# A change to a kernel

A Trainium2 kernel in raw Bass. Each change is traced through the code before it is run; then its result is given, and at the end why.

## The reference

~~~python
import numpy as np
import jax
import jax.numpy as jnp
def _softmax(x, axis=-1):
    return jax.nn.softmax(x, axis=axis)
def _gelu(x):
    return jax.nn.gelu(x, approximate=True)
def _silu(x):
    return jax.nn.silu(x)
def _sigmoid(x):
    return jax.nn.sigmoid(x)
def _layernorm(x, axis=-1, eps=1e-05):
    m = jnp.mean(x, axis=axis, keepdims=True)
    v = jnp.var(x, axis=axis, keepdims=True)
    return (x - m) / jnp.sqrt(v + eps)
def _scatter_add(tgt, idx, src, axis=0):
    return tgt.at[idx].add(src)
def _segment_sum(src, seg, n):
    return jax.ops.segment_sum(src, seg, n)
kernel_name = 'mk_adaln_d1_jaxref_r4_d05638'
def setup_inputs(seed: int=0):
    np.random.seed(seed)
    _w = jnp.asarray
    def _L0_attn_setup():
        import jax, jax.numpy as jnp
        import numpy as np
        import math
        N_HEAD = 16
        EPS = 1e-06
        def _phi(x, omega):
            m = omega.shape[1]
            proj = jnp.einsum('bhtd,dm->bhtm', x, omega)
            norm_sq_half = 0.5 * jnp.sum(x * x, axis=-1, keepdims=True)
            return jnp.exp(proj - norm_sq_half) / math.sqrt(m)
        key = jax.random.key(seed)
        ks = jax.random.split(key, 4)
        B, T, C = (2, 256, 256)
        d_h, m = (C // N_HEAD, 128)
        x = jax.random.normal(ks[0], (B, T, C), dtype=jnp.float32)
        W_attn = jax.random.normal(ks[1], (C, 3 * C), dtype=jnp.float32) * (1.0 / math.sqrt(C))
        b_attn = jnp.zeros((3 * C,), dtype=jnp.float32)
        W_proj = jax.random.normal(ks[2], (C, C), dtype=jnp.float32) * (1.0 / math.sqrt(C))
        b_proj = jnp.zeros((C,), dtype=jnp.float32)
        omega = jax.random.normal(ks[3], (d_h, m), dtype=jnp.float32)
        return {'x': x, 'W_attn': W_attn, 'b_attn': b_attn, 'W_proj': W_proj, 'b_proj': b_proj, 'omega': omega}
    _L0_attn_in = _L0_attn_setup()
    def _L0_ffn_setup():
        import jax, jax.numpy as jnp
        import numpy as np
        TOP_K = 2
        key = jax.random.key(seed)
        ks = jax.random.split(key, 7)
        B_, S, D, F, E, R = (2, 512, 256, 1024, 4, 4)
        x = jax.random.normal(ks[0], (B_, S, D), dtype=jnp.float32)
        Wg = jax.random.normal(ks[1], (E, D), dtype=jnp.float32) * (1.0 / np.sqrt(D))
        bg = jnp.zeros((E,), dtype=jnp.float32)
        Wi = jax.random.normal(ks[2], (F, D), dtype=jnp.float32) * (1.0 / np.sqrt(D))
        Wo = jax.random.normal(ks[3], (D, F), dtype=jnp.float32) * (1.0 / np.sqrt(F))
        A = jax.random.normal(ks[4], (E, R, D), dtype=jnp.float32) * (1.0 / np.sqrt(D))
        Bm = jax.random.normal(ks[5], (E, F, R), dtype=jnp.float32) * 0.01
        return {'x': x, 'Wg': Wg, 'bg': bg, 'Wi': Wi, 'Wo': Wo, 'A': A, 'B': Bm}
    _L0_ffn_in = _L0_ffn_setup()
    _L0_c = _w((lambda *s: np.random.randn(*s).astype(np.float32) * 0.05)(2, 256))
    _L0_wmod = _w((lambda *s: np.random.randn(*s).astype(np.float32) * 0.05)(256, 6 * 256) * 256 ** (-0.5))
    _d = {'L0_attn_x': _L0_attn_in['x'], 'L0_attn_W_attn': _L0_attn_in['W_attn'], 'L0_attn_b_attn': _L0_attn_in['b_attn'], 'L0_attn_W_proj': _L0_attn_in['W_proj'], 'L0_attn_b_proj': _L0_attn_in['b_proj'], 'L0_attn_omega': _L0_attn_in['omega'], 'L0_ffn_Wg': _L0_ffn_in['Wg'], 'L0_ffn_bg': _L0_ffn_in['bg'], 'L0_ffn_Wi': _L0_ffn_in['Wi'], 'L0_ffn_Wo': _L0_ffn_in['Wo'], 'L0_ffn_A': _L0_ffn_in['A'], 'L0_ffn_B': _L0_ffn_in['B'], 'L0_c': _L0_c, 'L0_wmod': _L0_wmod}
    _x0 = _d['L0_attn_x']
    _d['L0_attn_x'] = jax.random.normal(jax.random.fold_in(jax.random.key(seed), 1), (2, 2048, 256), dtype=_x0.dtype)
    del _x0
    return _d
def reference(L0_attn_x, L0_attn_W_attn, L0_attn_b_attn, L0_attn_W_proj, L0_attn_b_proj, L0_attn_omega, L0_ffn_Wg, L0_ffn_bg, L0_ffn_Wi, L0_ffn_Wo, L0_ffn_A, L0_ffn_B, L0_c, L0_wmod):
    def _L0_attn_ref(x, W_attn, b_attn, W_proj, b_proj, omega):
        import jax, jax.numpy as jnp
        import numpy as np
        import math
        N_HEAD = 16
        EPS = 1e-06
        def _phi(x, omega):
            m = omega.shape[1]
            proj = jnp.einsum('bhtd,dm->bhtm', x, omega)
            norm_sq_half = 0.5 * jnp.sum(x * x, axis=-1, keepdims=True)
            return jnp.exp(proj - norm_sq_half) / math.sqrt(m)
        B, T, C = x.shape
        nh = N_HEAD
        d_h = C // nh
        qkv = x @ W_attn + b_attn
        q, k, v = jnp.split(qkv, 3, axis=-1)
        q = q.reshape(B, T, nh, d_h).transpose(0, 2, 1, 3)
        k = k.reshape(B, T, nh, d_h).transpose(0, 2, 1, 3)
        v = v.reshape(B, T, nh, d_h).transpose(0, 2, 1, 3)
        scale = 1.0 / math.sqrt(d_h)
        q = q * scale
        k = k * scale
        phi_q = _phi(q, omega)
        phi_k = _phi(k, omega)
        kv = phi_k[..., :, None] * v[..., None, :]
        S = jnp.cumsum(kv, axis=2)
        Z = jnp.cumsum(phi_k, axis=2)
        num = jnp.einsum('bhtm,bhtmd->bhtd', phi_q, S)
        den = jnp.einsum('bhtm,bhtm->bht', phi_q, Z)[..., None] + EPS
        y = num / den
        y = y.transpose(0, 2, 1, 3).reshape(B, T, C)
        return y @ W_proj + b_proj
    def _L0_ffn_ref(x, Wg, bg, Wi, Wo, A, B):
        import jax, jax.numpy as jnp
        import numpy as np
        TOP_K = 2
        E = Wg.shape[0]
        logits = jnp.einsum('bsd,ed->bse', x, Wg) + bg
        scores = jax.nn.softmax(logits, axis=-1)
        topv, topi = jax.lax.top_k(scores, TOP_K)
        w = jnp.sum(jax.nn.one_hot(topi, E, dtype=x.dtype) * topv[..., None], axis=-2)
        base = jnp.einsum('bsd,fd->bsf', x, Wi)
        lora_low = jnp.einsum('bsd,erd->bser', x, A)
        lora = jnp.einsum('bser,efr->bsef', lora_low, B)
        h = jax.nn.relu(base[:, :, None, :] + lora)
        expert_out = jnp.einsum('bsef,df->bsed', h, Wo)
        out = jnp.einsum('bse,bsed->bsd', w, expert_out)
        return out
    x = L0_attn_x
    mod = (_silu(L0_c) @ L0_wmod).reshape(L0_c.shape[0], 6, 1, -1)
    sa, ca, ga, sb, cb, gb = (mod[:, 0], mod[:, 1], mod[:, 2], mod[:, 3], mod[:, 4], mod[:, 5])
    ga = (2 * (ga >= 0) - 1) * jnp.maximum(jnp.abs(ga), 0.25)
    gb = (2 * (gb >= 0) - 1) * jnp.maximum(jnp.abs(gb), 0.25)
    h = _layernorm(x, axis=-1) * (1 + ca) + sa
    x = x + ga * _L0_attn_ref(h, L0_attn_W_attn, L0_attn_b_attn, L0_attn_W_proj, L0_attn_b_proj, L0_attn_omega)
    h = _layernorm(x, axis=-1) * (1 + cb) + sb
    x = x + gb * _L0_ffn_ref(h, L0_ffn_Wg, L0_ffn_bg, L0_ffn_Wi, L0_ffn_Wo, L0_ffn_A, L0_ffn_B)
    return x
_drawn_inputs = setup_inputs
def setup_inputs(seed=0):
    import zlib
    import numpy as np
    out = dict(_drawn_inputs(seed))
    spreads = {'L0_attn_b_attn': (0.0, 0.1), 'L0_attn_b_proj': (0.0, 0.1), 'L0_ffn_bg': (0.0, 0.1)}
    factors = {}
    for name, (base, spread) in spreads.items():
        noise = np.random.default_rng([zlib.crc32(name.encode()), seed]).standard_normal(out[name].shape)
        drawn = base * np.exp(spread * noise) if base else spread * noise
        out[name] = jnp.asarray(drawn.astype(out[name].dtype))
    for name, factor in factors.items():
        out[name] = (out[name] * factor).astype(out[name].dtype)
    return out
~~~

## The kernel

This version passes the check below. Parts that the changes do not touch are left out, as marked.

~~~python
from contextlib import ExitStack
import concourse.bass as bass
from concourse import mybir
P = 128
B, SEQ, C = 2, 2048, 256
H, DH, M = 16, 16, 128
F, E, R = 1024, 4, 4
T = 512
NT = T // P
KT = C // P
FT = F // P
NB = B * SEQ // T
BLOCKS_PER_ROW = SEQ // T
PAIRS = H // 2
GROUP = 4
GROUPS = H // GROUP
VA = P // GROUP
PAIR_ROWS = 2 * DH
XROWS = 3 * PAIR_ROWS + 4
LORA = E * R
LROWS = 96
# ... lines 22 to 34 left out
class Signal:
    def __init__(self, sem, per):
        self.sem, self.per = sem, per
    def at(self, n, c):
        return n * self.per + c
def wait(eng, signal, n, c):
    eng.wait_ge(signal.sem, signal.at(n, c))
def build(nc, x, w_attn, b_attn, w_proj, b_proj, omega, wg, bg, wi, wo, lora_a, lora_b, cond, wmod,
          consts, norm_rows, out, parts_out, norms_out):
    ctx = ExitStack()
    with ctx:
        def sb(name, shape, dt=F32):
            return ctx.enter_context(nc.sbuf_tensor(name, shape, dt))
        def sig(name, per=0):
            return Signal(ctx.enter_context(nc.semaphore(name)), per)
        const = sb("const", [P, sum(CONSTS.values())])
        at, cols = 0, {}
        for name, width in CONSTS.items():
            cols[name] = const[:, at:at + width]
            at += width
# ... lines 55 to 61 stand in the diff
        omega_x = sb("omega_x", [XROWS, 2 * M], F32R)
        om_r, om_l = sb("om_r", [DH, M], F32R), sb("om_l", [DH, M], F32R)
        nrow_r = sb("nrow_r", [4, 2 * M], F32R)
        qk_bias = sb("qk_bias", [P, 4])
        v_bias = sb("v_bias", [P, C])
        bg_row = sb("bg_row", [P, E])
        neg_half, neg_one, eps = (sb(name, [P, NT]) for name in ("neg_half", "neg_one", "eps"))
        mod1 = sb("mod1", [P, B, 2 * KT])
        mod2 = sb("mod2", [P, B, 2 * C + 2 * KT])
        mod1_now = sb("mod1_now", [P, 2 * KT])
# ... lines 72 to 81 left out
        qk_r, qk_l = sb("qk_r", [P, 4, T], F32R), sb("qk_l", [P, 4, T], F32R)
        norm_r, norm_l = sb("norm_r", [P, T], F32R), sb("norm_l", [P, T], F32R)
        xq = sb("xq", [XROWS, 2, PAIRS, T], F32R)
        v_ones = sb("v_ones", [P, NT, H, VA])
        phq = sb("phq", [P, 2, GROUP, T])
# ... lines 87 to 99 stand in the diff
        rmax = sb("rmax", [P, 4, NT])
        ex, exo = sb("ex", [P, NT, E + 1]), sb("exo", [P, NT, E + 1])
        wsum, w1 = sb("wsum", [P, NT]), sb("w1", [P, NT])
# ... lines 103 to 108 stand in the diff
        wmod_raw = [flat(phq[:, k])[:, 0:6 * C] for k in range(KT)]
        wa_raw = [flat(phkT[:, k])[:, 0:3 * C] for k in range(KT)]
# ... lines 111 to 117 stand in the diff
        s_rep = tg[:].rearrange("p b n -> p (b n)")[:, 0:KT * B * P].rearrange("p (k b m) -> p k b m", k=KT, b=B)
        def bank(name):
            return ctx.enter_context(nc.psum_tensor(name, [P, 512], F32))
        ring = [bank(f"ring{i}") for i in range(4)]
        pa = [bank("pa0"), bank("pa1")]
        prod = ctx.enter_context(nc.psum_tensor("prod", [P, NT, 2, P], F32))
        pb = [prod[:, 2 * b:2 * b + 2].rearrange("p c k m -> p (c k m)") for b in range(2)]
        qk_bank = [pa[0], pa[1], ring[2], ring[3]]
        z_bank = [ring[0], ring[3], ring[1], ring[2]]
        score_bank = lambda q, a: (pa if q else pb)[a]
        proj_bank = lambda tile: pb[tile % 2] if tile < 2 * TILES else ring[tile % 4]
        ld_cond, ld_x, ld_const = sig("ld_cond"), sig("ld_x"), sig("ld_const")
        ld_mod, ld_attn, ld_late, ld_low = sig("ld_mod"), sig("ld_attn"), sig("ld_late"), sig("ld_low")
        om_parts, om_moved = sig("om_parts"), sig("om_moved")
        set_const, set_silu, set_wa, set_mod, set_gate = (sig("set_" + x) for x in ("const", "silu", "wa", "mod", "gate"))
        set_act, mods_ps, gates_ps, set_pool = sig("set_act"), sig("mods_ps"), sig("gates_ps"), sig("set_pool")
        wp_done = sig("wp_done")
        late_pe, late_vec, late_act = sig("late_pe"), sig("late_vec"), sig("late_act")
        x_loaded, tok_free = sig("x_loaded", 16), sig("tok_free", 1)
        ln1_vec, ln1_pool, hn_ready = sig("ln1_vec", 8), sig("ln1_pool", 4), sig("hn_ready", 4)
        hT_ps, hT_r, hT_parts = sig("hT_ps", 2), sig("hT_r", 4), sig("hT_parts", 2)
        qk_ps, qk_full, sq_ready = sig("qk_ps", 4), sig("qk_full", 4), sig("sq_ready", 4)
        qk_split = sig("qk_split", 4)
        norm_mm, norm_full, norm_split = sig("norm_mm", 1), sig("norm_full", 1), sig("norm_split", 1)
        qk_out = [sig("q_out", 2 * 16), sig("k_out", 2 * 16)]
        norm_out, moved = sig("norm_out", 2 * 16), sig("moved", 10 * 16)
        v_ps, v_done = sig("v_ps", 2), sig("v_done", 2)
# ... lines 145 to 150 left out
        mod2_set, mod1_set, mod2c_set = sig("mod2_set", 1), sig("mod1_set", 1), sig("mod2c_set", 1)
# ... lines 152 to 155 left out
        h2_ps = sig("h2_ps", 2)
        h2_full, h2_r, h2_parts = [sig("h2_full0", 1), sig("h2_full1", 1)], sig("h2_r", 2), sig("h2_parts", 2)
        lg_ps, lg_done, lt_ps = sig("lg_ps", 1), sig("lg_done", 1), sig("lt_ps", 1)
        low_split, low_masked = sig("low_split", 2), sig("low_masked", 2)
# ... lines 160 to 166 stand in the diff
        out_rows = out.rearrange("b (n t p) c -> (b n) p t c", p=P, t=NT)
        def block_rows(rows, n):
# ... lines 169 to 175 left out
        def _(sp):
            def move(dst, src):
                return sp.dma_start(dst.bitcast(F32), src.bitcast(F32))
            def load(signal, *pairs):
                for dst, src in pairs:
                    sp.dma_start(dst, src, allow_slow_non_contiguous=True).then_inc(signal.sem, 16)
            row_bc = lambda ap, w: ap.rearrange("(o c) -> o c", o=1).broadcast_to([P, w])
            load(ld_cond, *((cT[:, k, :], cond[:, k * P:(k + 1) * P].rearrange("b p -> p b")) for k in range(KT)))
            load(ld_x, (tok[:], x_rows[0]))
            load(ld_const, (const[:], consts))
            load(ld_mod, (wmod_raw[0], wmod[0:P, :]), (wmod_raw[1], wmod[P:C, :]))
            load(ld_attn, (om_f, omega), (nrow_f, norm_rows),
                 (wa_raw[0], w_attn[0:P, :]), (wa_raw[1], w_attn[P:C, :]),
                 (qk_bias[:], b_attn[0:2 * C].rearrange("(j p) -> p j", p=P)),
                 (v_bias[:], row_bc(b_attn[2 * C:3 * C], C)), (bp_row, row_bc(b_proj, C)),
                 (bg_row[:], row_bc(bg, E)))
            late = [(wi_raw[k].rearrange("p (t d) -> p t d", t=FT // 2),
# ... lines 193 to 197 left out
            for dst, src in late:
                sp.dma_start(dst, src).then_inc(ld_late.sem, 16)
# ... lines 200 to 202 left out
            for q in range(3):
                sp.dma_start(low_raw[32 * q:32 * q + LORA, :], a_rows).then_inc(ld_low.sem, 16)
            sp.dma_start(low_raw[LOGIT_ROW:LOGIT_ROW + E, :], wg).then_inc(ld_low.sem, 16)
            sp.wait_ge(om_parts.sem, 4)
            for a in range(2):
                for k, part in enumerate((om_r, om_l, om_r)):
                    row = k * PAIR_ROWS + a * DH
                    move(omega_x[row:row + DH, a * M:(a + 1) * M], part[:]).then_inc(om_moved.sem, 16)
            move(omega_x[3 * PAIR_ROWS:XROWS, :], nrow_r[:]).then_inc(om_moved.sem, 16)
            sp.sem_inc(out_done.sem, out_done.per)
            sp.sem_inc(scaled.sem, scaled.per)
            def front_moves(n):
                def out(kind):
                    tiles = slice(2 * kind, 2 * kind + 2)
                    wait(sp, qk_split, n, 2 * kind + 2)
                    for part, src in enumerate((qk_r, qk_l)):
                        sp.dma_start(parts_out[part, tiles].rearrange("j p t -> p j t"),
                                     src[:, tiles, :].bitcast(F32)).then_inc(qk_out[kind].sem, 16)
                def back(kind):
                    wait(sp, qk_out[kind], n, 32)
                    for k, part in enumerate((0, 0, 1)):
                        src = parts_out[part, 2 * kind:2 * kind + 2].rearrange("j (i r) t -> r (j i) t", r=PAIR_ROWS)
                        sp.dma_start(xq[k * PAIR_ROWS:(k + 1) * PAIR_ROWS, kind].bitcast(F32),
                                     src).then_inc(moved.sem, 16)
# ... lines 227 to 230 left out
                for part, src in enumerate((norm_r, norm_l)):
                    sp.dma_start(norms_out[part], src[:].bitcast(F32)).then_inc(norm_out.sem, 16)
                back(1)
                wait(sp, norm_out, n, 32)
                for part in range(2):
                    row = 3 * PAIR_ROWS + 2 * part
                    for a in range(2):
                        src = norms_out[part].rearrange("(j r) t -> r j t", r=VA)[a * GROUP:(a + 1) * GROUP]
# ... lines 239 to 241 left out
            def ffn_stores(n):
                dst = block_rows(out_rows, n)
                for b in range(2):
                    wait(sp, fin, n, b + 1)
                    sp.dma_start(dst[:, 2 * b:2 * b + 2, :],
                                 tg[:, b, :].rearrange("p (t c) -> p t c", t=2)).then_inc(out_done.sem, 16)
# ... lines 248 to 253 left out
                sp.dma_start(xr[:], block_rows(x_rows, i + 1)).then_inc(xr_loaded.sem, 16)
            ffn_stores(NB - 1)
# ... lines 256 to 269 stand in the diff
                            mm = pe.matmul(pa[0][:, col:col + B],
# ... lines 271 to 276 stand in the diff
                            mm = pe.matmul(dst[:, b * C:(b + 1) * C], s_rep[:, k, b, :],
                                           wmod_raw[k][:, which * C:(which + 1) * C],
                                           start=k == 0, stop=k == KT - 1)
                mm.then_inc(gates_ps.sem, 1)
            def transpose1(n):
                wait(pe, hn_ready, n, NT)
                for k in range(KT):
                    for t in range(NT):
                        mm = pe.transpose(ring[k][:, t * P:(t + 1) * P], tok[:, t, k * P:(k + 1) * P], ident)
# ... lines 286 to 300 left out
            def values(n):
                for t in range(NT):
                    dst = pb[t // 2][:, t % 2 * C:(t % 2 + 1) * C]
                    tt = slice(t * P, (t + 1) * P)
                    for k in range(KT):
                        mm = split3(dst, h_r[:, k, tt], h_l[:, k, tt],
                                    wa_r[:, k, 2 * C:3 * C], wa_l[:, k, 2 * C:3 * C], k == 0, k == KT - 1)
                    if t % 2:
# ... lines 309 to 315 stand in the diff
                        for t in range(4):
# ... lines 317 to 322 stand in the diff
                            f = (2 * q + t) * P
                            mm = pe.transpose((*pa, *pb)[q][:, (t * KT + k) * P:(t * KT + k + 1) * P],
# ... lines 325 to 343 stand in the diff
                    dst = proj_bank(tile)
                    if tile == 0:
                        wait(pe, moved, n, moved.per)
# ... lines 347 to 359 left out
            def scores(n, q, a):
# ... lines 361 to 368 left out
                for c in range(NT):
                    tt = slice(c * P, (c + 1) * P)
# ... lines 371 to 373 left out
            def products(n, gr):
                if gr == 0:
                    wait(pe, v_done, n, 2)
# ... lines 377 to 450 left out
            def projection(n, front_next):
                wait(pe, yT_done, n, KT)
                if front_next:
                    wait(pe, qk_split, n + 1, 2)
                row = n // BLOCKS_PER_ROW
                for t in range(NT):
                    dst = pa[t // 2][:, t % 2 * C:(t % 2 + 1) * C]
                    for k in range(KT):
                        w = wp_ga[:, row, k, :] if isinstance(n, int) else \
                            wp_ga[:, bass.ds(row, 1), k, :].rearrange("p o c -> p (o c)")
                        mm = pe.matmul(dst, yT[:, k, t * P:(t + 1) * P], w, start=k == 0, stop=k == KT - 1)
                    if t % 2:
                        mm.then_inc(prj_ps.sem, 1)
            def base(n, f, ks=range(KT)):
# ... lines 465 to 471 stand in the diff
            def ffn_head(n, front_next):
                for t in range(NT):
                    wait(pe, h2n_ready[t // 2], n, t % 2 + 1)
                    for k, dst in enumerate((ring[3], ring[1])):
# ... lines 476 to 505 left out
            def experts(n, front_next):
                tile = 0
                for f in range(FT + 3):
# ... lines 509 to 519 left out
                    if 1 <= f <= FT:
# ... lines 521 to 524 left out
                        pe.matmul(z_bank[(f - 1) % 4][:], lora_w[:, w], low2, start=False, stop=True,
                                  skip_group_check=True).then_inc(z2_ps.sem, 1)
                    if front_next:
                        if f == 1:
                            wait(pe, v_done, n + 1, 2)
                        for _ in range(AHEAD.get(f, 0)):
                            features(n + 1, tile // TILES, [tile % TILES])
                            tile += 1
                    if f >= 3:
# ... lines 534 to 560 stand in the diff
                y_transpose(n)
                if front_next:
# ... lines 563 to 576 left out
        def _(act):
            def setup():
                act.wait_ge(ld_cond.sem, 16 * KT)
                act.activation(sT[:], cT[:], ACT.Exp, scale=-1.0).then_inc(set_act.sem, 1)
                act.wait_ge(ld_attn.sem, 16 * ATTN_LOADS)
                act.activation(qk_bias[:], qk_bias[:], ACT.Copy, scale=Q_SCALE).then_inc(set_act.sem, 1)
            def front_hT(n):
                wait(act, mod1_set, n, 1)
                for k in range(KT):
                    wait(act, hT_ps, n, k + 1)
                    for dst in (h_f, h_r):
                        act.activation(dst[:, k, :], ring[k][:], ACT.Identity, bias=mod1_now[:, KT + k:KT + k + 1],
                                       scale=mod1_now[:, k:k + 1]).then_inc(hT_r.sem, 1)
# ... lines 590 to 595 left out
            def front_norm(n):
                wait(act, norm_mm, n, 1)
# ... lines 598 to 609 stand in the diff
                    wait(act, proj_ps, n, tile + 1)
                    slot = q // 2 % 2
                    if k >= 4:
                        c = 2 * (k - 4) * P
                        dst = am_phk[:, 1 + slot, 2 * (q % 2):2 * (q % 2) + 2, c:c + 2 * P]\
                            .rearrange("p a (c m) -> p c a m", c=2)
                        src = proj_bank(tile)[:].rearrange("p (c a m) -> p c a m", c=2, a=2)
                    else:
                        dst = (phq[:, slot, 2 * (q % 2) + k // 2, :], phkT[:, q % 2, k // 2, :])[k % 2]
                        src = proj_bank(tile)[:]
                    act.activation(dst, src, ACT.Exp).then_inc(exp_done.sem, 1)
            def attend(n, front_next):
                features(n, 2, range(TILES))
                for gr in range(GROUPS):
# ... lines 624 to 627 left out
                    act.activation(prod_sb[:, 0:2].rearrange("p c k m -> p (c k m)"), pb[0],
                                   ACT.Copy).then_inc(copied[0].sem, 1)
# ... lines 630 to 635 left out
            def y_copy(n):
                for k in range(KT):
                    wait(act, yT_ps, n, k + 1)
                    act.activation(yT[:, k, :], ring[k][:], ACT.Copy).then_inc(yT_done.sem, 1)
            def ffn(n, front_next):
# ... lines 641 to 648 left out
                for k in range(KT):
                    wait(act, h2_full[k], n, 1)
                    act.activation(h_r[:, k, :], h_f[:, k, :], ACT.Copy).then_inc(h2_r.sem, 1)
                wait(act, lg_ps, n, 1)
                act.activation(lg, ring[2][:], ACT.Copy).then_inc(lg_done.sem, 1)
                wait(act, rt, n, 10)
                act.activation(exo[:], ex[:], ACT.Exp).then_inc(rt_exp.sem, 1)
                tile = 0
                for f in range(FT + 3):
# ... lines 658 to 664 stand in the diff
                        act.activation(rho, pa[1][:], ACT.Copy).then_inc(rho_done.sem, 1)
                    for _ in range(AHEAD.get(f, 0) if front_next else 0):
# ... lines 667 to 693 left out
        def _(dve):
            def chain(signal):
                count = [0]
                def step(ins):
                    count[0] += 1
                    ins.then_inc(signal.sem, 1)
                    dve.wait_ge(signal.sem, count[0])
                return step
# ... lines 702 to 706 left out
            def setup_silu():
                step = chain(set_silu)
# ... lines 709 to 715 left out
            def setup_attention():
                dve.wait_ge(ld_attn.sem, 16 * ATTN_LOADS)
                dve.tensor_copy(om_r[:], om_f).then_inc(om_parts.sem, 1)
                dve.tensor_copy(nrow_r[:], nrow_f).then_inc(om_parts.sem, 1)
# ... lines 720 to 724 left out
                dve.tensor_tensor(om_l[:], om_f, om_r[:].bitcast(F32), ALU.subtract).then_inc(om_parts.sem, 1)
                dve.wait_ge(set_wa.sem, 2 * KT)
                for k in range(KT):
                    dve.scalar_tensor_tensor(wa_l[:, k, qk], wa_raw[k][:, qk], Q_SCALE, wa_r[:, k, qk].bitcast(F32),
# ... lines 729 to 750 stand in the diff
                    step(dve.tensor_scalar(tmp, tmp, 0.0, 2.0, ALU.is_ge, ALU.mult))
                    step(dve.scalar_tensor_tensor(gate, tmp, -1.0, gate, ALU.add, ALU.mult))
                step(dve.tensor_tensor(mod2[:, :, C:2 * C], ga_rows, over_tiles(bp_row, B), ALU.mult))
# ... lines 754 to 757 left out
            def normalize_apply(n, src, pool, ready):
                wait(dve, pool, n, 3)
                for t in range(NT if src is tok else 2):
                    dve.tensor_scalar(tok[:, t, :], src[:, t, :], mv[:, t, 0:1], rstd[:, t:t + 1],
                                      ALU.subtract, ALU.mult).then_inc(ready.sem, 1)
            def ln1_stats(n, first):
# ... lines 764 to 770 left out
                if not first:
                    dve.tensor_copy(mod1_now[:], row_of(mod1, n)).then_inc(mod1_set.sem, 1)
                for t in range(NT):
                    dve.bn_aggr(mv[:, t, :], stats[:, t, :]).then_inc(ln1_vec.sem, 1)
            def h2_copy(n):
                wait(dve, h2_ps, n, 2)
                dve.tensor_scalar(h_f[:, 1, :], ring[1][:], mod2_cols[:, 1:2], mod2_cols[:, KT + 1:KT + 2],
                                  ALU.mult, ALU.add).then_inc(h2_full[1].sem, 1)
            def split_h(n, rounded, per, parts):
                for k in range(KT):
                    wait(dve, rounded, n, per * (k + 1))
                    dve.tensor_tensor(h_l[:, k, :], h_f[:, k, :], h_r[:, k, :].bitcast(F32),
                                      ALU.subtract).then_inc(parts.sem, 1)
            def split_qk(n, j):
                wait(dve, sq_ready, n, j + 1)
                dve.scalar_tensor_tensor(qk_l[:, j, :], qk_bank[j][:], qk_bias[:, j:j + 1],
                                         qk_r[:, j, :].bitcast(F32), ALU.add, ALU.subtract).then_inc(qk_split.sem, 1)
            def split_norm(n):
                wait(dve, norm_full, n, 1)
                dve.tensor_tensor(norm_l[:], ring[0][:], norm_r[:].bitcast(F32),
                                  ALU.subtract).then_inc(norm_split.sem, 1)
            def values(n):
                for b in range(2):
                    wait(dve, v_ps, n, b + 1)
                    dve.tensor_tensor(v_ones[:, 2 * b:2 * b + 2, :, 0:DH],
                                      pb[b].rearrange("p (t h d) -> p t h d", t=2, d=DH),
                                      over_tiles(v_bias[:], 2).rearrange("p t (h d) -> p t h d", d=DH),
                                      ALU.add).then_inc(v_done.sem, 1)
            def setup_late():
                dve.wait_ge(ld_late.sem, 16 * LATE_LOADS)
# ... lines 801 to 820 stand in the diff
                wait(dve, a_ps, n, 2 * q + a + 1)
                dve.tensor_tensor(am[:, 2 * (q % 2) + a, :].rearrange("p (c t) -> p c t", c=NT),
                                  score_bank(q, a)[:].rearrange("p (c t) -> p c t", c=NT),
                                  over_tiles(causal, NT), ALU.min).then_inc(am_done.sem, 1)
            def advance_state(n, gr):
# ... lines 826 to 830 left out
                dve.tensor_copy(s_sb[:, 0, :], start).then_inc(s_step.sem, 1)
                for c in range(NT):
                    wait(dve, s_step, n, c0 + c + 1)
                    after = s_sb[:, c + 1, :] if c + 1 < NT else state[:, 1, gr, :]
                    dve.tensor_tensor(after, s_sb[:, c, :], prod[:, c, 1, :], ALU.add).then_inc(s_step.sem, 1)
            def add_reads(n, gr):
                wait(dve, read_ps, n, gr + 1)
# ... lines 838 to 843 stand in the diff
                dve.reciprocal(rden[:], den[:]).then_inc(y_step.sem, 1)
                wait(dve, y_step, n, 3 * gr + 2)
                dve.tensor_tensor(y[:, :, gr * GROUP * DH:(gr + 1) * GROUP * DH]
                                  .rearrange("p c (j d) -> p c j d", j=GROUP), o[:, :, :, 0:DH],
# ... lines 848 to 879 left out
            def residual(n):
                wait(dve, xr_biased, n, 1)
                for b in range(2):
                    wait(dve, prj_ps, n, b + 1)
                    two = xr[:, 2 * b:2 * b + 2, :].rearrange("p t c -> p (t c)")
# ... lines 885 to 892 left out
            def router(n):
# ... lines 894 to 934 left out
                dve.tensor_copy(r2[:, 0, :].rearrange("p (t m) -> p t m", t=NT), last_bc(exo[:, :, E:E + 1], P))\
                   .then_inc(rt.sem, 1)
# ... lines 937 to 944 stand in the diff
                if front_next:
                    wait(dve, norm_out, n + 1, 32)
# ... lines 947 to 953 stand in the diff
                for f in range(FT):
# ... lines 955 to 964 stand in the diff
                                             pa[t // 2][:, t % 2 * C:(t % 2 + 1) * C], w1[:, t:t + 1], gb_now,
                                             ALU.mult, ALU.mult).then_inc(scaled.sem, 1)
                for b in range(2):
                    wait(dve, scaled, n + 1, 2 * b + 2)
                    dve.tensor_tensor(tg[:, b, :], tg[:, b, :],
                                      xr[:, 2 * b:2 * b + 2, :].rearrange("p t c -> p (t c)"),
                                      ALU.add).then_inc(fin.sem, 1)
# ... lines 972 to 981 left out
            ln1_stats(0, True)
# ... lines 983 to 995 stand in the diff
                    split_qk(n + 1, 1)
# ... lines 997 to 1012 left out
        def _(pool):
            def setup():
# ... lines 1015 to 1017 left out
                pool.wait_ge(ld_late.sem, 16 * LATE_LOADS)
# ... lines 1019 to 1024 left out
            def rstd_of(n, vec, sem):
                wait(pool, vec, n, 2 * NT)
                pool.tensor_tensor(neg_mean[:], mv[:, :, 0], neg_one[:], ALU.mult).then_inc(sem.sem, 1)
                pool.tensor_tensor(var_eps[:], mv[:, :, 1], eps[:], ALU.add).then_inc(sem.sem, 1)
# ... lines 1029 to 1032 left out
            def attend(n, front_next):
                row = n // BLOCKS_PER_ROW
                src = mod2[:, row, 0:2 * C] if isinstance(n, int) else \
# ... lines 1036 to 1039 left out
            def residual(n):
                wait(pool, xr_loaded, n, 16)
                wait(pool, mod2_set, n, 1)
                two = xr[:]
# ... lines 1044 to 1080 left out
def kernel(**inputs):
# ... lines 1082 to 1092 left out
    parts_out = nc.dram_tensor("qk_parts", (2, 4, P, T), F32, kind="Internal").ap()
    norms_out = nc.dram_tensor("norm_parts", (2, P, T), F32, kind="Internal").ap()
# ... lines 1095 to 1097 left out
~~~

## The check

Each version is built for the chip and then run in the instruction-level simulator with its race detector on. The run must end, and the outputs must be finite and agree with the reference within bounds. A version can fail by a data race, a semaphore race, a deadlock, NaN or inf, wrong values, a read of memory that it has not written, or a refusal by the build. The simulator fills memory that was never written with NaN and refuses most reads of bytes that still belong to an earlier tile.

## Change 1, to the kernel above

~~~diff
--- before.py
+++ after.py
@@ -55,7 +55,7 @@
         ident, causal, headsum, prio = (cols[name] for name in CONSTS)
         wa_r, wa_l = sb("wa_r", [P, KT, 3 * C], F32R), sb("wa_l", [P, KT, 3 * C], F32R)
         wi_r, wi_l = sb("wi_r", [P, KT, F], F32R), sb("wi_l", [P, KT, F], F32R)
-        wo_t = sb("wo_t", [P, FT, C])
+        wo_r, wo_l = sb("wo_r", [P, FT, C], F32R), sb("wo_l", [P, FT, C], F32R)
         wp_ga = sb("wp_ga", [P, B, KT, C])
         low_t = sb("low_t", [P, KT, P])
         lora_w = sb("lora_w", [LROWS, F], F32R)
@@ -87,13 +87,12 @@
         phkT = sb("phkT", [P, 2, 2, T])
         am_phk = sb("am_phk", [P, 3, GROUP, T])
         am = am_phk[:, 0]
-        prod_sb, oT_sb = sb("prod_sb", [P, NT, 2, P]), sb("oT_sb", [P, NT, P])
+        prod_sb = sb("prod_sb", [P, NT, 2, P])
         s_sb = sb("s_sb", [P, NT, P])
+        oT_sb = s_sb
         state = sb("state", [P, 2, GROUPS, P])
         den, rden = sb("den", [P, NT, GROUP]), sb("rden", [P, NT, GROUP])
-        y = sb("y", [P, NT, C])
         tg = sb("tg", [P, 2, 2 * C])
-        low = sb("low", [LROWS, T], F32R)
         low1, low2 = norm_r[0:LROWS], norm_l[0:LROWS]
         mk1, mk2 = sb("mk1", [P, NT, LROWS]), sb("mk2", [P, NT, LROWS])
         route = sb("route", [P, 8, NT, E])
@@ -103,6 +102,8 @@
         qk_sq = phq[:, 0]
         g, rho = phq[:, 1], am[:, 3]
         yT = phkT[:, 0]
+        y = tg[:].rearrange("p b (t c) -> p (b t) c", t=2)
+        g_r, g_l, low = qk_r[:, 0:3], qk_l[:, 0:3], qk_r[0:LROWS, 3]
         r2, lg = am[:, 0:2], am[:, 2]
         h_f = am_phk[:, 1, 0:2]
         flat = lambda ap: ap.rearrange("p a t -> p (a t)")
@@ -111,7 +112,8 @@
         wi_raw = [flat(am_phk[:, 2, 2 * k:2 * k + 2]) for k in range(2)]
         wo_raw = [flat(am[:, 2 * k:2 * k + 2]) for k in range(KT)]
         low_raw = tg[:, 1, 0:C]
-        om_f, nrow_f, bp_row = y[0:DH, 2, 0:M], y[0:4, 3, 0:2 * M], flat(oT_sb[:])[:, 0:C]
+        om_f, nrow_f = am_phk[0:DH, 1, 3, 0:M], am_phk[0:4, 1, 3, M:3 * M]
+        bp_row, gate_rows = flat(phkT[:, 0])[:, 3 * C:4 * C], am_phk[:, 1, 2].rearrange("p (b c) -> p b c", b=B)
         wp = flat(s_sb[:]).rearrange("p (k c) -> p k c", k=KT)
         ga_rows = prod_sb[:, 1:3].rearrange("p b k m -> p b (k m)")
         lora_raw = prod_sb[:, 0, 0, :].rearrange("p (t e r) -> p t e r", t=FT, e=E)
@@ -160,7 +162,7 @@
         rt, rt_exp, mask_ps = sig("rt", 24), sig("rt_exp", 1), sig("mask_ps", 2)
         rho_ps, rho_done = sig("rho_ps", 1), sig("rho_done", 1)
         z1_ps, r1_done, z2_ps = sig("z1_ps", FT), sig("r1_done", FT), sig("z2_ps", FT)
-        g_step, wo_mm, fin = sig("g_step", 2 * FT), sig("wo_mm", FT), sig("fin", 2)
+        g_step, wo_mm, fin = sig("g_step", 4 * FT), sig("wo_mm", FT), sig("fin", 2)
         scaled = sig("scaled", NT)
         out_done = sig("out_done", 32)
         x_rows = x.rearrange("b (n t p) c -> (b n) p t c", p=P, t=NT)
@@ -256,14 +258,16 @@
             wait(sp, out_done, NB, out_done.per)
         @block.tensor
         def _(pe):
-            def split3(dst, w_r, w_l, v_r, v_l, first, last):
-                pe.matmul(dst, w_r, v_r, start=first, stop=False)
-                pe.matmul(dst, w_l, v_r, start=False, stop=False)
-                return pe.matmul(dst, w_r, v_l, start=False, stop=last)
-            def setup_mods():
+            def split3(dst, w_r, w_l, v_r, v_l, first, last, shared=False):
+                pe.matmul(dst, w_r, v_r, start=first, stop=False, skip_group_check=shared)
+                pe.matmul(dst, w_l, v_r, start=False, stop=False, skip_group_check=shared)
+                return pe.matmul(dst, w_r, v_l, start=False, stop=last, skip_group_check=shared)
+            def setup_mods(step):
                 pe.wait_ge(ld_mod.sem, 16 * KT)
                 pe.wait_ge(set_silu.sem, 4)
                 for m, which in enumerate((1, 0, 4, 3)):
+                    if m // 2 != step:
+                        continue
                     for half in range(KT):
                         col = (m * KT + half) * B
                         for k in range(KT):
@@ -271,6 +275,7 @@
                                       wmod_raw[k][:, which * C + half * P:which * C + half * P + P],
                                       sT[:, k, :], start=k == 0, stop=k == KT - 1)
                 mm.then_inc(mods_ps.sem, 1)
+            def setup_gates():
                 for which, dst in ((2, pb[0]), (5, pb[1])):
                     for b in range(B):
                         for k in range(KT):
@@ -309,7 +314,6 @@
                         mm.then_inc(v_ps.sem, 1)
             def setup_late():
                 pe.wait_ge(ld_late.sem, 16 * LATE_LOADS)
-                wait(pe, v_done, 0, 2)
                 wait(pe, norm_split, 0, 1)
                 for k in range(KT):
                     for half in range(2):
@@ -317,6 +321,8 @@
                             mm = pe.transpose(ring[2 * k + half][:, t * P:(t + 1) * P],
                                               wi_raw[half][:, t * C + k * P:t * C + (k + 1) * P], ident)
                         mm.then_inc(late_pe.sem, 1)
+                pe.wait_ge(set_mod.sem, 4)
+                pe.wait_ge(set_gate.sem, 6)
                 for q in range(4):
                     for t in range(2):
                         for k in range(KT):
@@ -325,19 +331,18 @@
                                               wo_raw[k][:, f:f + P], ident)
                     mm.then_inc(late_pe.sem, 1)
                 pe.wait_ge(ld_low.sem, 16 * 4)
-                pe.wait_ge(late_vec.sem, 2)
+                pe.wait_ge(late_vec.sem, 1)
                 for k in range(KT):
                     mm = pe.transpose(ring[0][:, k * P:(k + 1) * P], low_raw[:, k * P:(k + 1) * P], ident)
                 mm.then_inc(late_pe.sem, 1)
                 pe.wait_ge(set_pool.sem, 9)
-                pe.wait_ge(late_vec.sem, 6)
+                pe.wait_ge(late_vec.sem, 3)
                 for half, src in enumerate((mk1, mk2)):
                     for t in range(4):
                         mm = pe.transpose(ring[1 + half][0:LROWS, t * P:(t + 1) * P], src[:, t, :], ident)
                     mm.then_inc(late_pe.sem, 1)
-                pe.wait_ge(late_vec.sem, 12)
-                pe.wait_ge(late_act.sem, 5)
-                pe.wait_ge(wp_done.sem, B)
+                pe.wait_ge(late_act.sem, 8)
+                pe.wait_ge(late_vec.sem, 8)
             def features(n, p, tiles=range(TILES)):
                 for k in tiles:
                     tile = p * TILES + k
@@ -465,7 +470,7 @@
                 if f == 0:
                     wait(pe, h2_parts, n, 2)
                 if f >= 4:
-                    wait(pe, g_step, n, 2 * (f - 4) + 1)
+                    wait(pe, g_step, n, 4 * (f - 4) + 1)
                 w = slice(f * P, (f + 1) * P)
                 for k in ks:
                     split3(z_bank[f % 4][:], wi_r[:, k, w], wi_l[:, k, w], h_r[:, k, :], h_l[:, k, :], k == 0, False)
@@ -534,27 +539,33 @@
                         k = f - 3
                         if k == 0:
                             wait(pe, rho_done, n, 1)
-                        wait(pe, g_step, n, 2 * k + 2)
+                        wait(pe, g_step, n, 4 * k + 4)
                         for t in range(NT):
-                            mm = pe.matmul(pa[t // 2][:, t % 2 * C:(t % 2 + 1) * C], g[:, k % 4, t * P:(t + 1) * P],
-                                           wo_t[:, k, :], start=k == 0 and t % 2 == 0, stop=k == FT - 1,
-                                           skip_group_check=True)
+                            tt = slice(t * P, (t + 1) * P)
+                            mm = split3(pa[t // 2][:, t % 2 * C:(t % 2 + 1) * C], g_r[:, k % 3, tt], g_l[:, k % 3, tt],
+                                        wo_r[:, k, :], wo_l[:, k, :], k == 0 and t % 2 == 0, k == FT - 1, True)
                         mm.then_inc(wo_mm.sem, 1)
             pe.wait_ge(ld_const.sem, 16)
             transpose1(0)
-            setup_mods()
+            setup_mods(0)
             pe.wait_ge(set_wa.sem, 4 * KT)
-            pe.wait_ge(set_mod.sem, 4)
+            pe.wait_ge(set_mod.sem, 2)
             for j in range(4):
                 qk(0, j)
             norms(0)
-            pe.wait_ge(set_gate.sem, 11)
             values(0)
+            wait(pe, qk_split, 0, 4)
+            setup_mods(1)
+            wait(pe, v_done, 0, 2)
+            setup_gates()
             setup_late()
             pe.wait_ge(om_moved.sem, 16 * 7)
             pe.nop().then_inc(tok_free.sem, 1)
             features(0, 0)
             features(0, 1)
+            pe.wait_ge(late_act.sem, 11)
+            pe.wait_ge(late_vec.sem, 10)
+            pe.wait_ge(wp_done.sem, B)
             def after_attend(n, front_next):
                 if front_next:
                     qk(n + 1, 2, [1])
@@ -598,12 +609,20 @@
                 act.activation(norm_r[:], ring[0][:], ACT.Copy).then_inc(norm_full.sem, 1)
             def setup_late():
                 for q in range(4):
+                    act.wait_ge(late_pe.sem, q + 1)
+                    w = slice(q % 2 * T, (q % 2 + 1) * T)
+                    act.activation(wi_r[:, q // 2, w], ring[q][:], ACT.Copy).then_inc(late_act.sem, 1)
+                for q in range(4):
                     act.wait_ge(late_pe.sem, 5 + q)
-                    act.activation(wo_t[:, 2 * q:2 * q + 2, :].rearrange("p t c -> p (t c)"), (*pa, *pb)[q][:],
+                    act.activation(wo_r[:, 2 * q:2 * q + 2, :].rearrange("p t c -> p (t c)"), (*pa, *pb)[q][:],
                                    ACT.Copy).then_inc(late_act.sem, 1)
                 act.wait_ge(late_pe.sem, 9)
                 act.activation(low_t[:].rearrange("p k m -> p (k m)"), ring[0][:, 0:KT * P],
                                ACT.Copy).then_inc(late_act.sem, 1)
+                for half in range(2):
+                    act.wait_ge(late_pe.sem, 10 + half)
+                    act.activation(lora_w[:, half * T:(half + 1) * T], ring[1 + half][0:LROWS, :],
+                                   ACT.Copy).then_inc(late_act.sem, 1)
             def features(n, q, tiles):
                 for k in tiles:
                     tile = q * TILES + k
@@ -658,7 +677,7 @@
                     if f < FT:
                         wait(act, z1_ps, n, f + 1)
                         if f >= 4:
-                            wait(act, wo_mm, n, f - 3)
+                            wait(act, g_step, n, 4 * (f - 3))
                         act.activation(g[:, f % 4, :], z_bank[f % 4][:], ACT.Relu).then_inc(r1_done.sem, 1)
                     if f == 0:
                         wait(act, rho_ps, n, 1)
@@ -729,22 +748,22 @@
                                              ALU.mult, ALU.subtract).then_inc(set_wa.sem, 1)
                     dve.tensor_tensor(wa_l[:, k, v], wa_raw[k][:, v], wa_r[:, k, v].bitcast(F32),
                                       ALU.subtract).then_inc(set_wa.sem, 1)
-            def setup_mods():
-                step = chain(set_mod)
-                dve.wait_ge(mods_ps.sem, 1)
-                mods = pa[0][:, 0:8 * B].rearrange("p (m b) -> p b m", b=B)
-                step(dve.tensor_scalar(mod1[:, :, 0:KT], mods[:, :, 0:2], 1.0, None, ALU.add))
-                step(dve.tensor_copy(mod1[:, :, KT:2 * KT], mods[:, :, 2:4]))
-                dve.tensor_copy(mod1_now[:], mod1[:, 0, :]).then_inc(mod1_set.sem, 1)
-                step(dve.tensor_scalar(mod2[:, :, 2 * C:2 * C + KT], mods[:, :, 4:6], 1.0, None, ALU.add))
-                step(dve.tensor_copy(mod2[:, :, 2 * C + KT:2 * C + 2 * KT], mods[:, :, 6:8]))
+            mod_step = chain(set_mod)
+            def setup_mods(step):
+                dve.wait_ge(mods_ps.sem, step + 1)
+                mods = pa[0][:, 0:8 * B].rearrange("p (m b) -> p b m", b=B)[:, :, 4 * step:4 * step + 4]
+                dst = (mod1, mod2)[step][:, :, (0, 2 * C)[step]:]
+                mod_step(dve.tensor_scalar(dst[:, :, 0:KT], mods[:, :, 0:KT], 1.0, None, ALU.add))
+                mod_step(dve.tensor_copy(dst[:, :, KT:2 * KT], mods[:, :, KT:2 * KT]))
+                if step == 0:
+                    dve.tensor_copy(mod1_now[:], mod1[:, 0, :]).then_inc(mod1_set.sem, 1)
             def setup_gates():
                 step = chain(set_gate)
                 dve.wait_ge(gates_ps.sem, 1)
                 for q, src in enumerate(pb):
                     rows = src.rearrange("p (b c) -> p b c", b=B)
                     gate = (ga_rows, mod2[:, :, 0:C])[q]
-                    tmp = y[:, 0:2, :]
+                    tmp = gate_rows
                     step(dve.tensor_copy(tmp, rows))
                     step(dve.scalar_tensor_tensor(gate, tmp, -1.0, tmp, ALU.mult, ALU.max))
                     step(dve.tensor_scalar(gate, gate, 0.25, None, ALU.max))
@@ -801,20 +820,20 @@
                 for row in range(B):
                     dve.tensor_tensor(wp_ga[:, row], wp, over_tiles(ga_rows[:, row], KT),
                                       ALU.mult).then_inc(wp_done.sem, 1)
-                for k in range(KT):
-                    for half in range(2):
-                        q = 2 * k + half
-                        dve.wait_ge(late_pe.sem, q + 1)
-                        w = slice(half * T, (half + 1) * T)
-                        dve.tensor_copy(wi_r[:, k, w], ring[q][:]).then_inc(late_vec.sem, 1)
-                        dve.wait_ge(late_vec.sem, 2 * q + 1)
-                        dve.tensor_tensor(wi_l[:, k, w], ring[q][:], wi_r[:, k, w].bitcast(F32),
-                                          ALU.subtract).then_inc(late_vec.sem, 1)
+                for q in range(4):
+                    dve.wait_ge(late_act.sem, q + 1)
+                    w = slice(q % 2 * T, (q % 2 + 1) * T)
+                    dve.tensor_tensor(wi_l[:, q // 2, w], ring[q][:], wi_r[:, q // 2, w].bitcast(F32),
+                                      ALU.subtract).then_inc(late_vec.sem, 1)
+                for q in range(4):
+                    dve.wait_ge(late_act.sem, 5 + q)
+                    two = slice(2 * q, 2 * q + 2)
+                    dve.tensor_tensor(wo_l[:, two, :].rearrange("p t c -> p (t c)"), (*pa, *pb)[q][:],
+                                      wo_r[:, two, :].rearrange("p t c -> p (t c)").bitcast(F32),
+                                      ALU.subtract).then_inc(late_vec.sem, 1)
                 for half in range(2):
-                    dve.wait_ge(late_pe.sem, 10 + half)
+                    dve.wait_ge(late_act.sem, 10 + half)
                     w = slice(half * T, (half + 1) * T)
-                    dve.tensor_copy(lora_w[:, w], ring[1 + half][0:LROWS, :]).then_inc(late_vec.sem, 1)
-                    dve.wait_ge(late_vec.sem, 9 + 2 * half)
                     dve.tensor_tensor(lora_w[32:64, w], ring[1 + half][32:64, :], lora_w[32:64, w].bitcast(F32),
                                       ALU.subtract).then_inc(late_vec.sem, 1)
             def causal_scores(n, q, a):
@@ -838,6 +857,8 @@
                 dve.tensor_tensor(oT_sb[:], prod_sb[:, :, 0, :], prod[:, :, 1, :], ALU.add).then_inc(oT_added.sem, 1)
             def divide(n, gr):
                 wait(dve, o_ps, n, gr + 1)
+                if gr == 0:
+                    wait(dve, out_done, n, out_done.per)
                 o = prod[:, :, 0, :].rearrange("p c (j d) -> p c j d", j=GROUP)
                 dve.tensor_scalar(den[:], o[:, :, :, DH], EPS_DEN, None, ALU.add).then_inc(y_step.sem, 1)
                 wait(dve, y_step, n, 3 * gr + 1)
@@ -937,8 +958,11 @@
                 dve.tensor_reduce(wsum[:], exo[:, :, 0:E], AX.X, ALU.add).then_inc(rt.sem, 1)
                 return count
             def mask_low(n, front_next):
+                if front_next:
+                    for kind in range(2):
+                        wait(dve, qk_out[kind], n + 1, 32)
                 wait(dve, lg_done, n, 1)
-                dve.tensor_copy(low[:], lg[0:LROWS]).then_inc(low_split.sem, 1)
+                dve.tensor_copy(low, lg[0:LROWS]).then_inc(low_split.sem, 1)
                 wait(dve, low_split, n, 1)
                 dve.tensor_tensor(low[64:96, :], lg[64:96], low[64:96, :].bitcast(F32),
                                   ALU.subtract).then_inc(low_split.sem, 1)
@@ -947,7 +971,7 @@
                 wait(dve, low_split, n, 2)
                 for q, (dst, src) in enumerate(((low1, pa[1][:]), (low2, pa[0][:]))):
                     wait(dve, mask_ps, n, q + 1)
-                    dve.tensor_tensor(dst, low[:].bitcast(F32), src[0:LROWS],
+                    dve.tensor_tensor(dst, low.bitcast(F32), src[0:LROWS],
                                       ALU.mult).then_inc(low_masked.sem, 1)
             def experts(n):
                 wait(dve, rho_done, n, 1)
@@ -955,10 +979,16 @@
                     wait(dve, z2_ps, n, f + 1)
                     dve.scalar_tensor_tensor(r2[:, f % 2, :], z_bank[f % 4][:], 0.0, rho, ALU.max,
                                              ALU.mult).then_inc(g_step.sem, 1)
-                    wait(dve, g_step, n, 2 * f + 1)
+                    wait(dve, g_step, n, 4 * f + 1)
                     dve.tensor_tensor(g[:, f % 4, :], g[:, f % 4, :], r2[:, f % 2, :], ALU.add).then_inc(g_step.sem, 1)
+                    wait(dve, g_step, n, 4 * f + 2)
+                    if f >= 3:
+                        wait(dve, wo_mm, n, f - 2)
+                    dve.tensor_copy(g_r[:, f % 3, :], g[:, f % 4, :]).then_inc(g_step.sem, 1)
+                    wait(dve, g_step, n, 4 * f + 3)
+                    dve.tensor_tensor(g_l[:, f % 3, :], g[:, f % 4, :], g_r[:, f % 3, :].bitcast(F32),
+                                      ALU.subtract).then_inc(g_step.sem, 1)
             def finish(n):
-                wait(dve, out_done, n, out_done.per)
                 wait(dve, wo_mm, n, FT)
                 for t in range(NT):
                     dve.scalar_tensor_tensor(tg[:, t // 2, t % 2 * C:(t % 2 + 1) * C],
@@ -983,13 +1013,14 @@
             setup_silu()
             normalize_apply(0, tok, ln1_pool, hn_ready)
             setup_attention()
-            setup_mods()
+            setup_mods(0)
             split_h(0, hT_r, 2, hT_parts)
             for j in range(4):
                 split_qk(0, j)
             split_norm(0)
+            values(0)
+            setup_mods(1)
             setup_gates()
-            values(0)
             setup_late()
             def after_attend(n, front_next):
                 if front_next:
~~~

### Trace

1. The hunks, in order.
- `wo_t` becomes `wo_r`, `wo_l` (F32R).
- `oT_sb` aliases `s_sb`; the `y` and `low` buffers go.
- `y` becomes a view of `tg`; `g_r`, `g_l`, `low` become views of `qk_r`, `qk_l`.
- `om_f`, `nrow_f`, `bp_row` move; `gate_rows` is new in `am_phk[:, 1, 2]`.
- `g_step` goes from 2 to 4 per f.
- PE: `split3` gets `shared`; `setup_mods` is cut into two steps; `setup_gates` is separate; both move after the block-0 `qk`, `norms`, `values`. The waits in `setup_late` change.
- ACT `setup_late` takes over the rounding copies; its relu waits on `g_step`.
- DVE: `setup_mods(step)`, new `setup_late`, an `out_done` wait in `divide`, `qk_out` waits in `mask_low`, two more ops per f in `experts`, and a new setup order.

2. Space. Added: one more [P, 8, 256] fp32 buffer, 8 KiB per partition. Removed: `oT_sb` 2 KiB, `y` 4 KiB, `low` 2 KiB. The net is zero, so space does not refuse it.

3. Does the `experts` ring of three deadlock or overlap? DVE does four increments per f: r2, add, `g_r`, `g_l`.
- f=0 ends at 4; PE's k=0 waits `4 * k + 4` = 4.
- f=3 rewrites slot 0 after `wait(dve, wo_mm, n, f - 2)` = 1, which is k=0. PE issues k=0 at its f=3 trip, which needs DVE only as far as the r2 op of f=1; z2 of f=3 comes on PE's next trip, so no cycle forms.
- f=7 wants `wo_mm` 5, which is k=4, issued at PE f=7 before z2 of 7.
- ACT's relu at f=4 waits `g_step` 4, by which DVE has finished every read of `g` slot 0.
- `base` at f=4 waits 1, the z_bank[0] read.
The counts agree.

4. Is the shared-bank accumulation right? For t=0, k=0 the first matmul has `start`, which clears the bits of bank pa[0]. For t=1 nothing starts: its columns overwrite on the first of the three matmuls and add on the next two. This is the idiom the Trainium skill's PSUM page gives for groups in one bank on disjoint columns. `g_r`, `g_l`, `wo_r`, `wo_l` are all written as F32R by ACT or DVE, so the operand types are consistent.

5. Are `g_r`, `g_l`, `low` written over live `qk_r`, `qk_l`? The next block's parts leave by DMA, and `mask_low` waits `qk_out[kind]`, n+1, 32 for both kinds before writing `low`; `experts` follows on the same engine. The wait placed on those DMAs themselves is `qk_split` of n+1. Lines 227-230 are left out, but `norm_out` of n+1 was already awaited in the same function. On the last block, the previous trip's waits covered its parts. Block n+2's `qk` matmuls follow all `wo` matmuls on PE's queue, so the ACT writes come after. No fault shows.

6. Is `y` in `tg` safe? `divide` at gr 0 waits `out_done` at n*32+32. For n=0 the `sem_inc` supplies 32; for n=1 the two stores of block 0 supply the rest. `s_rep` and `low_raw` in `tg` are read by PE before features start. `finish` waits `wo_mm` FT, which PE issues after `y_transpose`. `oT_sb` over `s_sb` depends on order in lines 826-830 and 848-879, which are left out; `add_reads` waits `read_ps` before writing it.

7. Are the setup PSUM hand-offs ordered? `qk(0, 0)` overwrites pa[0] after `set_mod` 2, both DVE reads of step 0. `setup_mods(1)` writes pa[0] columns 8 to 15 after `qk_split` 4. Gates write pb after `v_done` 2. The wo transposes wait `set_mod` 4 and `set_gate` 6, where 6 is the second pb copy. The ring reuse waits `late_vec` 1 and 3 cover q=0 and q=0..2. Features wait `late_act` 8 and `late_vec` 8. Totals are 4+4+1+2 = 11 on ACT and 4+4+2 = 10 on DVE, matching the later waits. The banks are covered.

8. Setup SBUF aliases. `bp_row` at `phkT[:, 0]` columns 768:1024 lies past `wa_raw[0]` (0:768), and its read is step 11 of `set_gate`, which DVE awaits before `late_vec` moves. `gate_rows` in `am_phk[:, 1, 2]` avoids `h_f` (0:2) and `om_f` (3). These hold.

9. The moved reads: who owns the bytes of `wmod_raw` when `setup_mods(1)` and `setup_gates` run? `wmod_raw = [flat(phq[:, k])[:, 0:6 * C] ...]`, so `wmod_raw[0]` is `phq[:, 0]`, flat columns 0:1536. The context also has `qk_sq = phq[:, 0]`, all 4 × 512 = 2048 columns of the same bytes. Before the change, PE issued every `wmod_raw` read before the first `qk`. After it, the order is `setup_mods(0)`, `qk(0, 0..3)`, `norms(0)`, `values(0)`, `setup_mods(1)`, `setup_gates()`.

10. Has `qk_sq` been written by then? Every `split_qk` begins `wait(dve, sq_ready, n, j + 1)`, and PE now does `wait(pe, qk_split, 0, 4)` before `setup_mods(1)`. So all four squares of block 0 are complete. The writing line (590-595) is left out, but the buffer is named `qk_sq`, its signal is `sq_ready`, and `norms` runs on it. Nothing printed reloads `wmod` afterwards.

11. Which columns are lost? With k=0: `which` 4 reads 1024:1280 (square tile 2), `which` 3 reads 768:1024 (tile 1), `which` 2 reads 512:768 (tile 1), `which` 5 reads 1280:1536 (tile 2). All lie in overwritten tiles. Only k=1, in `phq[:, 1]`, still holds weights. `setup_mods(0)` ran in time, so `mod1` is right.

12. Is it a race? The squares precede these reads through `sq_ready`, DVE, `qk_split`, PE; the `setup_mods(0)` reads precede the squares through `qk_ps`. The clobber is ordered. The bytes are initialised and finite.

13. Does it show? True weights have size about 0.05/16 ≈ 0.003; squares of scaled q and k are plausibly well above that, and all non-negative. The reference turns each gate into a sign times max(|gate|, 0.25). A wrong half of the contraction flips signs, changing a gate from +0.25 to -0.25 over whole columns, for both `ga` and `gb`; `sb` and `cb` are wrong as well. That is beyond rounding.

14. Weighing. The expert pipeline, slot reuse and bank hand-offs close on printed waits. The one certain fault is the late read of `wmod_raw[0]` after `qk_sq` has replaced it, ordered on every schedule and finite. The unseen part is the order around `oT_sb`, on which a race could rest, but nothing printed shows one. The forecast is finite wrong outputs.

Verdict before the run: it gives wrong values (chance of passing: 5 in 100).

### Result

The version gave wrong values.

~~~text
output 0 (2, 2048, 256): relative error 2.066e-01 (under 2e-2 is asked for); farthest at (1, 0, 165): -0.8495020866394043 for -2.700613498687744
~~~

## Trying a fix

Steps 9 to 11 found it: `wmod_raw[0]` is read after `qk_sq` replaced it, giving wrong gates and the message's relative error 2.066e-01, with -0.8495 against -2.7006 at (1, 0, 165). Keeping columns 512:1536 of both weight halves in `phq[:, 1]` preserves the new order.

~~~diff
--- before.py
+++ after.py
@@ -108,5 +108,6 @@
         h_f = am_phk[:, 1, 0:2]
         flat = lambda ap: ap.rearrange("p a t -> p (a t)")
-        wmod_raw = [flat(phq[:, k])[:, 0:6 * C] for k in range(KT)]
+        wmod_early = [phq[:, 0, k, :] for k in range(KT)]
+        wmod_late = [flat(phq[:, 1, 2 * k:2 * k + 2]) for k in range(KT)]
         wa_raw = [flat(phkT[:, k])[:, 0:3 * C] for k in range(KT)]
         wi_raw = [flat(am_phk[:, 2, 2 * k:2 * k + 2]) for k in range(2)]
@@ -186,5 +187,6 @@
             load(ld_x, (tok[:], x_rows[0]))
             load(ld_const, (const[:], consts))
-            load(ld_mod, (wmod_raw[0], wmod[0:P, :]), (wmod_raw[1], wmod[P:C, :]))
+            load(ld_mod, *((wmod_early[k], wmod[k * P:(k + 1) * P, 0:2 * C]) for k in range(KT)),
+                 *((wmod_late[k], wmod[k * P:(k + 1) * P, 2 * C:6 * C]) for k in range(KT)))
             load(ld_attn, (om_f, omega), (nrow_f, norm_rows),
                  (wa_raw[0], w_attn[0:P, :]), (wa_raw[1], w_attn[P:C, :]),
@@ -264,7 +266,8 @@
                 return pe.matmul(dst, w_r, v_l, start=False, stop=last, skip_group_check=shared)
             def setup_mods(step):
-                pe.wait_ge(ld_mod.sem, 16 * KT)
+                wmod_raw = (wmod_early, wmod_late)[step]
+                pe.wait_ge(ld_mod.sem, 16 * 2 * KT)
                 pe.wait_ge(set_silu.sem, 4)
-                for m, which in enumerate((1, 0, 4, 3)):
+                for m, which in enumerate((1, 0, 2, 1)):
                     if m // 2 != step:
                         continue
@@ -277,5 +280,6 @@
                 mm.then_inc(mods_ps.sem, 1)
             def setup_gates():
-                for which, dst in ((2, pb[0]), (5, pb[1])):
+                wmod_raw = wmod_late
+                for which, dst in ((0, pb[0]), (3, pb[1])):
                     for b in range(B):
                         for k in range(KT):
~~~

The four squares fill `phq[:, 0]`, where only the columns read before `qk` remain. The late 2 × 1024 columns fill `phq[:, 1]` exactly and outlive `features(0, 0)` and `features(0, 1)`, which write slot 0. No space is added. Four loads raise `ld_mod` to 64, which PE awaits in full. The risks are an unseen user of the old name or count, and a second value fault in the unseen `oT_sb` order; neither seems likely. Chance of passing: 88 in 100.

The patched version passed the check.

The pass confirms that the clobbered weights were the failure, and no second fault shows; the patched version was not run on a chip. The patch cures the fault: PE's late reads now take bytes that `qk_sq` does not cover, and the later place of `setup_mods(1)` and `setup_gates()` stays. It gives up no overlap of change 1, which already awaited every `ld_mod` load before `setup_mods(0)`. The hunks were not tested singly.

## Why change 1 failed

The rule comes from the code: two names share bytes, and the last write wins. In the earlier passing kernel one `setup_mods()` issued all reads of the weights before `qk(0, 0)`, and that order protected them.

The overwrite is ordered by semaphores, so a chip would read the same wrong bytes; this is not run there.

The trace in hindsight. Step 9 decided it, by setting the weights against the squares under the new PE order, and step 10 showed the squares complete. The columns in step 11 recount, as do the net zero space in step 2 and the totals in step 7. Step 1 is loose where it says that both move: `setup_mods(0)` stays before `qk`, as step 9 has it.

Step 10 took the writer of `qk_sq` from its name, since the line is left out, and step 13 guessed at the size of the squares; the results fit both. Step 6 left the order around `oT_sb` over `s_sb` open because of left-out lines. The failing run reported no race there, and the patched version passes with that alias in place.

To carry over. When setup work is moved later in a kernel, list every other name for the bytes it reads, and check whether any writer between the old place and the new one uses them; semaphores that order the write do not keep the old data.
